# A change to a kernel

A Trainium2 kernel in raw Bass. Each change is traced through the code before it is run; then its result is given, and at the end why.

## The inputs

From the reference program:

~~~python
kernel_name = 'mk_gnn_preln_d1_gnn_r16_14283c'
_drawn_inputs = setup_inputs
def setup_inputs(seed: int=0):
    np.random.seed(seed)
    _w = jnp.asarray
    def _rec_inputs():
        import jax
        import jax.numpy as jnp
        _gk = jax.random.key(seed)
        x = -0.000202 + 1 * jax.random.normal(jax.random.fold_in(_gk, 1), (6250, 128), jnp.float32)
        src = jax.random.randint(jax.random.fold_in(_gk, 2), (200000,), 0, 6250, jnp.int32)
        dst = jnp.minimum((6250 * jax.random.uniform(jax.random.fold_in(_gk, 3), (200000,)) ** 2.0).astype(jnp.int32), 99999)
        _o = jnp.argsort(dst, stable=True)
        src = src[_o]
        dst = dst[_o]
        return (x, src, dst)
    x, src, dst = _rec_inputs()
    def _L0_gnn_setup():
        import jax, jax.numpy as jnp
        import numpy as np
        N = 3125
        E = 50000
        DIN = 128
        H = 256
        DOUT = 128
        NEG_SLOPE = 0.01
        def _lin(key, din, dout):
            return jax.random.normal(key, (din, dout), jnp.float32) * (1.0 / np.sqrt(din))
        def _sage_conv(x, src, dst, Wl, bl, Wr):
            agg = jax.ops.segment_max(x[src], dst, num_segments=x.shape[0])
            agg = jnp.where(jnp.isfinite(agg), agg, 0.0)
            return agg @ Wl + bl + x @ Wr
        key = jax.random.key(seed)
        ks = jax.random.split(key, 10)
        return {'x': jax.random.normal(ks[0], (N, DIN), jnp.float32), 'edge_index': jax.random.randint(ks[1], (2, E), 0, N, dtype=jnp.int64), 'Wl1': _lin(ks[2], DIN, H), 'bl1': jnp.zeros((H,), jnp.float32), 'Wr1': _lin(ks[3], DIN, H), 'Wl2': _lin(ks[4], H, H), 'bl2': jnp.zeros((H,), jnp.float32), 'Wr2': _lin(ks[5], H, H), 'Wl3': _lin(ks[6], H, DOUT), 'bl3': jnp.zeros((DOUT,), jnp.float32), 'Wr3': _lin(ks[7], H, DOUT)}
    _L0_gnn_all = _L0_gnn_setup()
    _L0_gnn_in = {k: v for k, v in _L0_gnn_all.items() if k in ('Wl1', 'bl1', 'Wr1', 'Wl2', 'bl2', 'Wr2', 'Wl3', 'bl3', 'Wr3')}
    del _L0_gnn_all
    return {'x': x, 'src': src, 'dst': dst, 'L0_gnn_Wl1': _L0_gnn_in['Wl1'], 'L0_gnn_bl1': _L0_gnn_in['bl1'], 'L0_gnn_Wr1': _L0_gnn_in['Wr1'], 'L0_gnn_Wl2': _L0_gnn_in['Wl2'], 'L0_gnn_bl2': _L0_gnn_in['bl2'], 'L0_gnn_Wr2': _L0_gnn_in['Wr2'], 'L0_gnn_Wl3': _L0_gnn_in['Wl3'], 'L0_gnn_bl3': _L0_gnn_in['bl3'], 'L0_gnn_Wr3': _L0_gnn_in['Wr3']}
def setup_inputs(seed=0):
    import zlib
    import numpy as np
    out = dict(_drawn_inputs(seed))
    spreads = {'L0_gnn_bl1': (0.0, 0.27), 'L0_gnn_bl2': (0.0, 0.1), 'L0_gnn_bl3': (0.0, 0.285)}
    factors = {}
    for name, (base, spread) in spreads.items():
        noise = np.random.default_rng([zlib.crc32(name.encode()), seed]).standard_normal(out[name].shape)
        drawn = base * np.exp(spread * noise) if base else spread * noise
        out[name] = jnp.asarray(drawn.astype(out[name].dtype))
    for name, factor in factors.items():
        out[name] = (out[name] * factor).astype(out[name].dtype)
    return out
~~~

## The kernel

This version passes the check below. Parts that the changes do not touch are left out, as marked.

~~~python
from contextlib import ExitStack
import concourse.bass as bass
from concourse import mybir
ALU = mybir.AluOpType
ACT = mybir.ActivationFunctionType
AXIS = mybir.AxisListType
F32 = mybir.dt.float32
BF16 = mybir.dt.bfloat16
I32 = mybir.dt.int32
U32 = mybir.dt.uint32
P = 128
LANE_BITS = 7
BLOCKS = 9
BLOCK_COLS = 6
RING_COLS = BLOCKS * BLOCK_COLS
TAIL_TILES = 10
STORES = 5
BANKS = 3
STEP_PAIRS = RING_COLS // 2
BLOCK_PAIRS = BLOCK_COLS // 2
PRIMED = BANKS
ACT_TILES = 8
DMA = 16
LOWEST = -3.4028234663852886e38
TOP_EXPONENT = 0x7F000000
SLOPE = 0.01
EPS = 1e-5
NO_NODE = 1 << 20
def gnn_program(nc, x, src, dst, weights, out):
    NODES, F_IN = x.shape
    COLS = src.shape[1]
    TILES = NODES // P
    STEPS = -(-COLS // RING_COLS)
    LAST = COLS - (STEPS - 1) * RING_COLS
    TAIL_STEPS = TILES // TAIL_TILES
    PAIRS = TILES // 2
    assert TILES % TAIL_TILES == 0
    assert PAIRS < STEPS
    shapes = [wl.shape for wl, _, _ in weights]
    F_MAX = max(max(s) for s in shapes)
    KC_MAX = F_MAX // P
    LOG_ROWS = P * COLS + 1
    SCANS = COLS + 1
    LAST_PAIRS = -(-LAST // 2)
    LIFTS = (STEPS - 1) * STEP_PAIRS + LAST_PAIRS
    STAGED = STEPS * BLOCKS
    assert STEP_PAIRS % BANKS == 0 and BLOCK_COLS % 2 == 0
    assert TILES % 2 == 0 and PAIRS % STORES == 0 and TILES < LAST
    def width(b, last):
        return max(0, min(BLOCK_COLS, LAST - b * BLOCK_COLS)) if last else BLOCK_COLS
    def used_blocks(last):
        return [b for b in range(BLOCKS) if width(b, last)]
    def pairs_before(b, last):
        return min(b * BLOCK_PAIRS, LAST_PAIRS) if last else b * BLOCK_PAIRS
    LANDED = [DMA * ((STEPS - 1) * BLOCK_COLS + width(b, True)) for b in range(BLOCKS)]
    LOGGED = [DMA * (STEPS - 1 + (width(b, True) > 0)) for b in range(BLOCKS)]
    tables = [nc.dram_tensor(f"features_{l}", (NODES, s[0]), F32).ap() for l, s in enumerate(shapes)]
    widths = sorted({s[0] for s in shapes})
    logs = {w: nc.dram_tensor(f"running_max_log_{w}", (LOG_ROWS, w), F32).ap() for w in widths}
    with ExitStack() as ctx:
        def sb(name, shape, dt=F32):
            return ctx.enter_context(nc.sbuf_tensor(name, shape, dt))
        def ps(name, shape, dt=F32):
            return ctx.enter_context(nc.psum_tensor(name, shape, dt))
        def sem(name):
            return ctx.enter_context(nc.semaphore(name))
        ring = sb("ring", [P, RING_COLS * F_MAX])
# ... lines 68 to 70 left out
        HOT = P + TILES
        HOT_WORDS = RING_COLS * HOT // 2
        assert second >= TILES * F_IN and second + max(TILES * F_IN, HOT_WORDS) <= RING_COLS * F_MAX
        hot = ring[:, second:second + HOT_WORDS].bitcast(BF16).rearrange("p (c h) -> p c h", h=HOT)
        own = sb("own", [P, TILES * F_MAX])
        src_t = sb("src_t", [P, STEPS * RING_COLS], I32)
        dst_t = sb("dst_t", [P, COLS], I32)
        restart = sb("restart", [P, COLS])
        dst_lane = sb("dst_lane", [P, COLS], BF16)
        dst_tile = sb("dst_tile", [P, COLS], BF16)
        index_stage = sb("index_stage", [P, BLOCKS, BLOCK_COLS], I32)
# ... lines 82 to 91 left out
        ident = sb("ident", [P, P])
# ... lines 93 to 112 left out
        ends = sb("ends", [P, TILES])
# ... lines 114 to 120 left out
        carry_scan = sb("carry_scan", [P, KC_MAX, P])
        incoming = sb("incoming", [P, KC_MAX, P])
        patch = sb("patch", [P, F_MAX])
        turn_ps = [ps(f"turn_ps{b}", [P, 512]) for b in range(3)]
        mm_ps = [ps(f"mm_ps{b}", [P, 512]) for b in range(3)]
        hist_ps = turn_ps[2]
        carry_ps = ps("carry_ps", [P, 512])
        back_ps = ps("back_ps", [P, 512])
        scan_ps = [mm_ps[2], carry_ps, back_ps]
        lane_ps = turn_ps[1][:, 0:P]
        x_loaded = [sem(f"x_loaded{s}") for s in range(TAIL_STEPS)]
        edges_loaded, weights_loaded = sem("edges_loaded"), sem("weights_loaded")
# ... lines 133 to 136 left out
        h0_done, h0_stored, empty_stored = sem("h0_done"), sem("h0_stored"), sem("empty_stored")
        join_diag, join_spread = sem("join_diag"), sem("join_spread")
        index_staged, gathers_open = sem("index_staged"), sem("gathers_open")
        landed = [sem(f"landed{b}") for b in range(BLOCKS)]
        scan_done = sem("scan_done")
        logged = [sem(f"logged{b}") for b in range(BLOCKS)]
        lifted = sem("lifted")
        hot_ready, hot_used = sem("hot_ready"), [sem(f"hot_used{b}") for b in range(BLOCKS)]
        count_ready, count_spread, ends_step = sem("count_ready"), sem("count_spread"), sem("ends_step")
        in_loaded = [sem(f"in_loaded{b}") for b in range(2)]
# ... lines 147 to 149 left out
            sem("carry_turned"), sem("join_step"), sem("incoming_ready"), sem("incoming_turned"))
        patch_landed, patched, patch_stored = sem("patch_landed"), sem("patched"), sem("patch_stored")
        ends_open = sem("ends_open")
        end_landed = [sem(f"end_landed{t}") for t in range(TILES)]
        agg_turned, mask_done, guard_open, agg_done = (
            sem("agg_turned"), sem("mask_done"), sem("guard_open"), sem("agg_done"))
        z_ready, sum_done, scaled, leaked, h_done = (
            sem("z_ready"), sem("sum_done"), sem("scaled"), sem("leaked"), sem("h_done"))
        agg_zeroed = sem("agg_zeroed")
        h_stored = [sem(f"h_stored{k}") for k in range(STORES)]
        residual_loaded = sem("residual_loaded")
        BINS = NODES + 1
        SLOTS = BINS + P
        next_row = nc.dram_tensor("sort_next_row", (SLOTS, 1), F32).ap()
        sorted_src = nc.dram_tensor("sorted_src", (P * COLS, 1), I32).ap()
        sorted_dst = nc.dram_tensor("sorted_dst", (P * COLS, 1), I32).ap()
# ... lines 166 to 171 left out
        order_checked, order_summed, unsorted_known = (
            sem("order_checked"), sem("order_summed"), sem("unsorted_known"))
# ... lines 174 to 180 left out
        LAYERS = len(shapes)
        CONSTS = 14
        PREP = 14
        ENDS = 7
        N_WEIGHTS = 3 * LAYERS * DMA
        PER_OUT = PAIRS // STORES * DMA
        def log_block(l, step, b, columns):
            w = shapes[l][0]
            body = logs[w][0:P * COLS, :].rearrange("(p c) f -> p (c f)", p=P)
            return body[:, bass.ds((step * BLOCKS + b) * (BLOCK_COLS * w), columns * w)]
        block = ctx.enter_context(nc.Block())
        @block.gpsimd
        def _(pool):
# ... lines 194 to 247 left out
            for l, (w, _n) in enumerate(shapes):
# ... lines 249 to 253 left out
                def gather(i, first, last):
                    for b in used_blocks(last):
                        pool.wait_ge(index_staged, i * BLOCKS + (STAGED * l + b + 1))
                        if not first:
                            pool.wait_ge(logged[b], i * DMA + LOGGED[b] * l)
                        pool.sem_inc(gathers_open, 1)
                        for u in range(width(b, last)):
                            c = b * BLOCK_COLS + u
                            pool.indirect_dma_start(
                                ring[:, c * w:(c + 1) * w], None, tables[l],
                                bass.IndirectOffsetOnAxis(
                                    ap=index_stage[:, b, u:u + 1].bitcast(U32), axis=0),
                            ).then_inc(landed[b], DMA)
# ... lines 267 to 269 left out
                    gather(i, False, False)
                gather(STEPS - 1, False, True)
                for b in range(BLOCKS):
                    pool.wait_ge(logged[b], LOGGED[b] * (l + 1))
                pool.wait_ge(prep_done, PREP)
                pool.indirect_dma_start(
                    patch[:, 0:w], None, logs[w],
# ... lines 277 to 287 left out
                for t in range(TILES):
                    pool.indirect_dma_start(
                        ring[:, t * w:(t + 1) * w], None, logs[w],
                        bass.IndirectOffsetOnAxis(ap=end_row[:, t:t + 1].bitcast(U32), axis=0),
                    ).then_inc(end_landed[t], DMA)
        @block.vector
        def _(dve):
            dve.memset(ones[:, :], 1.0).then_inc(const_done, 1)
            dve.memset(eps[:, :], EPS).then_inc(const_done, 1)
            dve.memset(zero_tiles[:, :], 0.0).then_inc(const_done, 1)
            if COLS < STEPS * RING_COLS:
# ... lines 299 to 401 left out
                dve.wait_ge(sort_done, 6 * DMA)
            def stage_first_step():
                for b in range(BLOCKS):
                    dve.tensor_copy(index_stage[:, b, :], src_t[:, b * BLOCK_COLS:(b + 1) * BLOCK_COLS]
                                    ).then_inc(index_staged, 1)
            stage_first_step()
            dve.tensor_scalar(restart[:, :].bitcast(I32), dst_t[:, :], P - 1, None,
                              ALU.bitwise_and).then_inc(prep_done, 1)
            dve.wait_ge(prep_done, 1)
            dve.tensor_copy(dst_lane[:, :], restart[:, :].bitcast(I32)).then_inc(prep_done, 1)
# ... lines 412 to 414 left out
            dve.wait_ge(prep_done, 3)
            dve.tensor_copy(dst_tile[:, :], restart[:, :].bitcast(I32)).then_inc(prep_done, 1)
            dve.tensor_copy(cols[:, 0:1], dst_t[:, 0:1]).then_inc(prep_done, 1)
            dve.wait_ge(prep_done, 5)
            dve.tensor_scalar(restart[:, :], dst_t[:, :], cols[:, 0:1], None, ALU.is_equal).then_inc(prep_done, 1)
            dve.tensor_tensor(cols[:, 2:3], dst_t[:, 0:1], prev_last[:, :], ALU.is_equal).then_inc(prep_done, 1)
            dve.wait_ge(prep_done, 7)
# ... lines 422 to 437 left out
            for l, (w, n) in enumerate(shapes):
                kc = w // P
                def slot(c):
                    return scan_ps[c // 2 % BANKS][:, c % 2 * w:(c % 2 + 1) * w]
                def make_hot(i, b, wd):
                    dve.wait_ge(hot_used[b], i + 1)
                    at = bass.ds(i * RING_COLS + b * BLOCK_COLS, wd)
                    cols_b = slice(b * BLOCK_COLS, b * BLOCK_COLS + wd)
                    dve.tensor_tensor(hot[:, cols_b, 0:P],
                                      lane_ps.unsqueeze(1).to_broadcast([P, wd, P]),
                                      dst_lane[:, at].unsqueeze(2).to_broadcast([P, wd, P]),
                                      ALU.is_equal).then_inc(hot_ready, 1)
                    dve.tensor_tensor(hot[:, cols_b, P:HOT],
                                      lane_ps[:, 0:TILES].unsqueeze(1).to_broadcast([P, wd, TILES]),
                                      dst_tile[:, at].unsqueeze(2).to_broadcast([P, wd, TILES]),
                                      ALU.is_equal).then_inc(hot_ready, 1)
                def scan_step(i, last):
                    for b in used_blocks(last):
                        if l == 0:
                            make_hot(i, b, width(b, last))
                        dve.wait_ge(landed[b], i * (DMA * BLOCK_COLS) + (LANDED[b] * l + DMA * width(b, last)))
                        for u in range(width(b, last)):
                            c = b * BLOCK_COLS + u
                            if c % 2 == 0:
                                dve.wait_ge(lifted, i * STEP_PAIRS + (LIFTS * l + c // 2 + 1))
                            dve.wait_ge(scan_done, i * RING_COLS + (SCANS * l + c + 1))
                            dve.scalar_tensor_tensor(
                                out=slot(c), in0=slot(c - 1 if c else RING_COLS - 1),
                                scalar=restart[:, bass.ds(i * RING_COLS + c, 1)],
                                in1=ring[:, c * w:(c + 1) * w], op0=ALU.add, op1=ALU.max).then_inc(scan_done, 1)
                dve.wait_ge(const_done, CONSTS)
                if l == 0:
                    dve.wait_ge(h0_stored, DMA * TAIL_STEPS)
                else:
                    dve.wait_ge(lifted, LIFTS * l + PRIMED)
                dve.memset(slot(RING_COLS - 1), 0.0).then_inc(scan_done, 1)
                with dve.Fori(0, STEPS - 1) as i:
                    scan_step(i, False)
                scan_step(STEPS - 1, True)
                if l == 0:
                    dve.wait_ge(count_ready, 1)
                    dve.tensor_copy(count[:, :], hist_ps[:, 0:TILES]).then_inc(ends_step, 1)
# ... lines 480 to 510 left out
                def mask(q):
                    b = q % 3
                    dve.wait_ge(agg_turned, PAIRS * l + q + 1)
                    dve.tensor_scalar(finite[b][:, 0:2 * w], turn_ps[b][:, 0:2 * w].bitcast(I32),
                                      TOP_EXPONENT, TOP_EXPONENT, ALU.bitwise_and, ALU.bitwise_xor
                                      ).then_inc(mask_done, 1)
# ... lines 517 to 523 left out
                def add_own(q):
                    b = q % 3
                    dve.wait_ge(z_ready, PAIRS * l + q + 1)
                    dve.tensor_tensor(z_sum[b][:, 0:2 * n], mm_ps[b][:, 0:2 * n],
                                      own[:, q * 2 * n:(q + 1) * 2 * n], ALU.add).then_inc(sum_done, 1)
# ... lines 529 to 562 left out
        def _(pe):
            for b in range(BLOCKS):
                pe.sem_inc(hot_used[b], 1)
            pe.wait_ge(order_checked, 3)
            pe.matmul(back_ps[:, 0:1], ones[:, :], cols[:, 5:6], start=True, stop=True).then_inc(order_summed, 1)
            pe.wait_ge(join_diag, 2)
            for f in range(2):
                mm = pe.matmul(carry_ps[:, f * P:(f + 1) * P], ones[:, :], diag[:, f, :],
                               start=True, stop=True)
            mm.then_inc(join_spread, 1)
            pe.wait_ge(weights_loaded, N_WEIGHTS)
            for l, (w, n) in enumerate(shapes):
# ... lines 575 to 581 left out
                def own_project(j, p):
                    pe.wait_ge(in_copied, j * 2 + (TILES * l + p + 1))
                    for c in range(kc):
                        pe.matmul(mm_ps[p][:, 0:n], h_turned[p][:, c, :], wr_sb[l][:, c, :],
                                  start=(c == 0), stop=False)
                    pe.matmul(mm_ps[p][:, 0:n], ones[0:1, :], b_sb[l][:, :],
                              start=False, stop=True).then_inc(own_mm, 1)
                def own_pair(j):
                    for p in range(2):
                        own_turn(j, p)
                        own_project(j, p)
                def histogram(i, b, last):
                    pe.wait_ge(hot_ready, i * (2 * BLOCKS) + 2 * (b + 1))
                    for u in range(width(b, last)):
                        c = b * BLOCK_COLS + u
                        mm = pe.matmul(hist_ps[:, 0:TILES], hot[:, c, 0:P], hot[:, c, P:HOT],
                                       start=False, stop=False, skip_group_check=True)
                    mm.then_inc(hot_used[b], 1)
# ... lines 600 to 622 left out
                else:
                    with pe.Fori(0, PAIRS) as i:
                        own_pair(i)
                pe.wait_ge(lifted, LIFTS * (l + 1) + PRIMED)
                for c in range(kc):
                    turn = pe.transpose(carry_ps[:, c * P:(c + 1) * P],
                                        ring[:, (LAST - 1) * w + c * P:(LAST - 1) * w + (c + 1) * P], ident[:, :])
# ... lines 630 to 634 left out
                def turn_pair(q):
                    b = q % 3
                    if q >= 3:
                        pe.wait_ge(agg_done, PAIRS * l + q - 2)
                    for t in range(2):
                        k = 2 * q + t
                        pe.wait_ge(end_landed[k], DMA * (l + 1))
                        for c in range(kc):
                            turn = pe.transpose(turn_ps[b][:, t * w + c * P:t * w + (c + 1) * P],
                                                ring[:, k * w + c * P:k * w + (c + 1) * P], ident[:, :])
                    turn.then_inc(agg_turned, 1)
# ... lines 646 to 665 left out
        def _(act):
            def deviation(s):
                t = slice(s * TAIL_TILES, (s + 1) * TAIL_TILES)
                act.wait_ge(var_done, TAIL_TILES * (s + 1))
                nc.scalar.activation(std[:, t], mean_var[:, t, 1], ACT.Sqrt, bias=eps[:, 0:1]).then_inc(std_done, 1)
            act.sem_inc(lifted, PRIMED)
            act.wait_ge(const_done, CONSTS)
            deviation(0)
            for s in range(TAIL_STEPS):
# ... lines 675 to 682 left out
            for l, (w, n) in enumerate(shapes):
# ... lines 684 to 688 left out
                if l == LAYERS - 1:
                    act.dma_start(own[:, TILES * n:TILES * (n + F_IN)].rearrange("p (t f) -> p t f", f=F_IN),
                                  x.rearrange("(t p) f -> p t f", p=P)).then_inc(residual_loaded, DMA)
                def load(tile, p):
                    act.dma_start(h_in[p][:, 0:w], tables[l][bass.ds(tile * P, P), :]).then_inc(in_loaded[p], DMA)
                def lift(i, b, last):
                    for j in range(pairs_before(b, last), pairs_before(b + 1, last)):
                        c, wd = 2 * j, min(2, LAST - 2 * j) if last else 2
                        act.wait_ge(scan_done, i * RING_COLS + (SCANS * l + 1 + min(c + wd + 1, LAST if last else 1 << 20)))
                        nc.scalar.activation(ring[:, c * w:(c + wd) * w], scan_ps[j % BANKS][:, 0:wd * w],
                                             ACT.Copy).then_inc(lifted, 1)
                def stage(i, b, last):
                    if last:
                        if l < LAYERS - 1:
                            nc.scalar.activation(index_stage[:, b, :],
                                                 src_t[:, b * BLOCK_COLS:(b + 1) * BLOCK_COLS],
                                                 ACT.Copy).then_inc(index_staged, 1)
                    else:
                        nc.scalar.activation(
                            index_stage[:, b, :],
                            src_t[:, bass.ds(i * RING_COLS + (RING_COLS + b * BLOCK_COLS), BLOCK_COLS)],
                            ACT.Copy).then_inc(index_staged, 1)
                def keep_turned(j, p, more):
                    act.wait_ge(in_turned, j * 2 + (TILES * l + p + 1))
                    nc.scalar.activation(h_turned[p][:, :, :].rearrange("p c m -> p (c m)")[:, 0:w],
                                         turn_ps[0][:, 0:w], ACT.Copy).then_inc(in_copied, 1)
                    if more:
                        load(j * 2 + (p + 2), p)
                def keep_own(j, p):
                    act.wait_ge(own_mm, j * 2 + (TILES * l + p + 1))
                    act.wait_ge(weights_loaded, N_WEIGHTS)
                    nc.scalar.activation(own[:, bass.ds(j * (2 * n) + p * n, n)], mm_ps[p][:, 0:n],
                                         ACT.Copy).then_inc(own_done, 1)
                def lift_step(i, last, own_tiles, more):
                    for b in used_blocks(last):
                        lift(i, b, last)
                        stage(i, b, last)
                        if own_tiles and b in (0, 4):
                            keep_turned(i, b // 4, more)
                        elif own_tiles and b in (2, 6):
                            keep_own(i, b // 4)
                load(0, 0)
                load(1, 1)
                with act.Fori(0, PAIRS - 1) as i:
                    lift_step(i, False, True, True)
                lift_step(PAIRS - 1, False, True, False)
                if STEPS - 1 > PAIRS:
                    with act.Fori(PAIRS, STEPS - 1) as i:
                        lift_step(i, False, False, False)
                lift_step(STEPS - 1, True, False, False)
                for q in range(PAIRS):
                    b = q % 3
                    act.wait_ge(z_ready, PAIRS * l + q + 1)
# ... lines 742 to 744 left out
                                         scale=SLOPE).then_inc(scaled, 1)
        @block.sync
        def _(sp):
            x_rows = x.rearrange("(t p) f -> p t f", p=P)
            h0_rows = tables[0].rearrange("(t p) f -> p t f", p=P)
            for s in range(TAIL_STEPS):
                t = slice(s * TAIL_TILES, (s + 1) * TAIL_TILES)
                sp.dma_start(x_all[:, t, :], x_rows[:, t, :]).then_inc(x_loaded[s], DMA)
                if s == 0:
                    sp.dma_start(dst_t[:, :], dst).then_inc(edges_loaded, DMA)
                    with nc.allow_non_contiguous_dma(reason="one word of each partition's run of edges"):
                        sp.dma_start(prev_last[1:P, :], dst[0:P - 1, COLS - 1:COLS]).then_inc(edges_loaded, DMA)
            sp.dma_start(src_t[:, 0:COLS], src).then_inc(edges_loaded, DMA)
            for l, (wl, bl, wr) in enumerate(weights):
                sp.dma_start(wr_sb[l][:, :, :], wr.rearrange("(c p) n -> p c n", p=P)).then_inc(weights_loaded, DMA)
                sp.dma_start(wl_sb[l][:, :, :], wl.rearrange("(c p) n -> p c n", p=P)).then_inc(weights_loaded, DMA)
                sp.dma_start(b_sb[l][:, :], bl.rearrange("(a n) -> a n", a=1)).then_inc(weights_loaded, DMA)
            sp.wait_ge(const_done, CONSTS)
            for w in widths:
                sp.dma_start(logs[w][P * COLS:LOG_ROWS, :], empty_row[:, 0:w]).then_inc(empty_stored, DMA)
            for s in range(TAIL_STEPS):
                t = slice(s * TAIL_TILES, (s + 1) * TAIL_TILES)
                sp.wait_ge(h0_done, ACT_TILES * (s + 1))
                sp.wait_ge(h0_rest_done, s + 1)
                sp.dma_start(h0_rows[:, t, :], h0_all[:, t, :]).then_inc(h0_stored, DMA)
            for l, (w, n) in enumerate(shapes):
                def log_step(i, last):
                    for b in used_blocks(last):
                        c, columns = b * BLOCK_COLS, width(b, last)
                        sp.wait_ge(lifted, i * STEP_PAIRS + (LIFTS * l + PRIMED + pairs_before(b + 1, last)))
                        sp.dma_start(log_block(l, i, b, columns), ring[:, c * w:(c + columns) * w]
                                     ).then_inc(logged[b], DMA)
                with sp.Fori(0, STEPS - 1) as i:
                    log_step(i, False)
                log_step(STEPS - 1, True)
                made = tables[l + 1] if l < LAYERS - 1 else out
                for q in range(PAIRS):
                    sp.wait_ge(h_done, PAIRS * l + q + 1)
                    rows = made[q * 2 * P:(q + 1) * 2 * P, :]
                    sp.dma_start(rows.rearrange("(t p) f -> p t f", p=P),
                                 h_out[q % STORES][:, 0:2 * n].rearrange("p (t f) -> p t f", f=n)
                                 ).then_inc(h_stored[q % STORES], DMA)
            for b in range(STORES):
                sp.wait_ge(h_stored[b], PER_OUT * LAYERS)
def kernel(**inputs):
    import numpy as np
    import concourse.bacc as bacc
    from concourse.bass_utils import run_bass_kernel_spmd
    x = np.ascontiguousarray(inputs["x"])
    nodes, features = x.shape
    edges = inputs["src"].shape[0]
    group = P * TAIL_TILES
    rows = -(-nodes // group) * group
    cols = -(-edges // P)
    def filled(a, size, fill):
        whole = np.full(size, fill, a.dtype)
        whole[:a.shape[0]] = a
        return whole.reshape(P, -1)
    x_rows = np.zeros((rows, features), x.dtype)
    x_rows[:nodes] = x
    arrays = {
        "x": x_rows,
        "src": filled(np.asarray(inputs["src"]), P * cols, 0),
        "dst": filled(np.asarray(inputs["dst"]), P * cols, NO_NODE),
    }
    layers = [f"L0_gnn_{part}{l}" for l in (1, 2, 3) for part in ("Wl", "bl", "Wr")]
    for name in layers:
        arrays[name] = np.ascontiguousarray(inputs[name])
    nc = bacc.Bacc("TRN2", target_bir_lowering=False, num_devices=1)
    given = {
        name: nc.dram_tensor(name, a.shape, mybir.dt.from_np(a.dtype), kind="ExternalInput").ap()
        for name, a in arrays.items()
    }
    out = nc.dram_tensor("out", (rows, arrays["L0_gnn_Wl3"].shape[1]), F32, kind="ExternalOutput").ap()
    weights = [tuple(given[name] for name in layers[3 * l:3 * l + 3]) for l in range(3)]
    gnn_program(nc, given["x"], given["src"], given["dst"], weights, out)
    r = run_bass_kernel_spmd(nc, [arrays], core_ids=[0])
    return r.results[0]["out"][:nodes]
~~~

## The check

Each version is built for the chip and then run in the instruction-level simulator with its race detector on. The run must end, and the outputs must be finite and agree with the reference within bounds. A version can fail by a data race, a semaphore race, a deadlock, NaN or inf, wrong values, a read of memory that it has not written, or a refusal by the build. The simulator fills memory that was never written with NaN and refuses most reads of bytes that still belong to an earlier tile.

## Change 1, to the kernel above

~~~diff
--- before.py
+++ after.py
@@ -10,15 +10,16 @@
 U32 = mybir.dt.uint32
 P = 128
 LANE_BITS = 7
-BLOCKS = 9
+BLOCKS = 10
 BLOCK_COLS = 6
-RING_COLS = BLOCKS * BLOCK_COLS
+ROW_COLS = 2
+POOL_COLS = BLOCKS * BLOCK_COLS
+RING_COLS = POOL_COLS + ROW_COLS
+ROWS_AT = (BLOCKS - 1) * BLOCK_COLS
+ROW_REGS = 16
 TAIL_TILES = 10
 STORES = 5
-BANKS = 3
-STEP_PAIRS = RING_COLS // 2
-BLOCK_PAIRS = BLOCK_COLS // 2
-PRIMED = BANKS
+PRIMED = BLOCK_COLS + ROW_COLS
 ACT_TILES = 8
 DMA = 16
 LOWEST = -3.4028234663852886e38
@@ -35,25 +36,25 @@
     TAIL_STEPS = TILES // TAIL_TILES
     PAIRS = TILES // 2
     assert TILES % TAIL_TILES == 0
-    assert PAIRS < STEPS
+    assert PAIRS == STEPS - 1 and P // ROW_REGS < BLOCKS
     shapes = [wl.shape for wl, _, _ in weights]
     F_MAX = max(max(s) for s in shapes)
     KC_MAX = F_MAX // P
     LOG_ROWS = P * COLS + 1
     SCANS = COLS + 1
-    LAST_PAIRS = -(-LAST // 2)
-    LIFTS = (STEPS - 1) * STEP_PAIRS + LAST_PAIRS
     STAGED = STEPS * BLOCKS
-    assert STEP_PAIRS % BANKS == 0 and BLOCK_COLS % 2 == 0
-    assert TILES % 2 == 0 and PAIRS % STORES == 0 and TILES < LAST
+    assert TILES % 2 == 0 and PAIRS % STORES == 0 and LAST <= ROWS_AT
     def width(b, last):
         return max(0, min(BLOCK_COLS, LAST - b * BLOCK_COLS)) if last else BLOCK_COLS
+    def first_col(b):
+        return b * BLOCK_COLS + (ROW_COLS if b == BLOCKS - 1 else 0)
+    def logged_cols(b, last):
+        return (ROWS_AT, BLOCK_COLS + ROW_COLS) if b == BLOCKS - 1 else (b * BLOCK_COLS, width(b, last))
     def used_blocks(last):
         return [b for b in range(BLOCKS) if width(b, last)]
-    def pairs_before(b, last):
-        return min(b * BLOCK_PAIRS, LAST_PAIRS) if last else b * BLOCK_PAIRS
     LANDED = [DMA * ((STEPS - 1) * BLOCK_COLS + width(b, True)) for b in range(BLOCKS)]
     LOGGED = [DMA * (STEPS - 1 + (width(b, True) > 0)) for b in range(BLOCKS)]
+    LOGGED_FROM = [DMA * (b == BLOCKS - 1) for b in range(BLOCKS)]
     tables = [nc.dram_tensor(f"features_{l}", (NODES, s[0]), F32).ap() for l, s in enumerate(shapes)]
     widths = sorted({s[0] for s in shapes})
     logs = {w: nc.dram_tensor(f"running_max_log_{w}", (LOG_ROWS, w), F32).ap() for w in widths}
@@ -121,12 +122,15 @@
         carry_scan = sb("carry_scan", [P, KC_MAX, P])
         incoming = sb("incoming", [P, KC_MAX, P])
         patch = sb("patch", [P, F_MAX])
+        row_in = [sb(f"row_in{e}", [P, F_MAX]) for e in range(ROW_COLS)]
+        row_cols = sb("row_cols", [P, STEPS * ROW_COLS])
+        row_list = sb("row_list", [STEPS * ROW_COLS, P], I32)
+        row_next = [sb(f"row_next{e}", [1, P], I32) for e in range(ROW_COLS)]
         turn_ps = [ps(f"turn_ps{b}", [P, 512]) for b in range(3)]
         mm_ps = [ps(f"mm_ps{b}", [P, 512]) for b in range(3)]
         hist_ps = turn_ps[2]
         carry_ps = ps("carry_ps", [P, 512])
         back_ps = ps("back_ps", [P, 512])
-        scan_ps = [mm_ps[2], carry_ps, back_ps]
         lane_ps = turn_ps[1][:, 0:P]
         x_loaded = [sem(f"x_loaded{s}") for s in range(TAIL_STEPS)]
         edges_loaded, weights_loaded = sem("edges_loaded"), sem("weights_loaded")
@@ -140,7 +144,11 @@
         landed = [sem(f"landed{b}") for b in range(BLOCKS)]
         scan_done = sem("scan_done")
         logged = [sem(f"logged{b}") for b in range(BLOCKS)]
-        lifted = sem("lifted")
+        row_cols_ready, rows_turned, row_list_made = sem("row_cols_ready"), sem("rows_turned"), sem("row_list_made")
+        row_list_stored = sem("row_list_stored")
+        row_list_loaded = [sem(f"row_list_loaded{e}") for e in range(ROW_COLS)]
+        rows_open = sem("rows_open")
+        rows_landed = [[sem(f"rows_landed{l}_{e}") for e in range(ROW_COLS)] for l in range(len(shapes))]
         hot_ready, hot_used = sem("hot_ready"), [sem(f"hot_used{b}") for b in range(BLOCKS)]
         count_ready, count_spread, ends_step = sem("count_ready"), sem("count_spread"), sem("ends_step")
         in_loaded = [sem(f"in_loaded{b}") for b in range(2)]
@@ -150,7 +158,7 @@
             sem("carry_turned"), sem("join_step"), sem("incoming_ready"), sem("incoming_turned"))
         patch_landed, patched, patch_stored = sem("patch_landed"), sem("patched"), sem("patch_stored")
         ends_open = sem("ends_open")
-        end_landed = [sem(f"end_landed{t}") for t in range(TILES)]
+        end_landed = [sem(f"end_landed{q}") for q in range(PAIRS)]
         agg_turned, mask_done, guard_open, agg_done = (
             sem("agg_turned"), sem("mask_done"), sem("guard_open"), sem("agg_done"))
         z_ready, sum_done, scaled, leaked, h_done = (
@@ -158,6 +166,7 @@
         agg_zeroed = sem("agg_zeroed")
         h_stored = [sem(f"h_stored{k}") for k in range(STORES)]
         residual_loaded = sem("residual_loaded")
+        row_lists = nc.dram_tensor("row_lists", (STEPS * ROW_COLS, P), I32).ap()
         BINS = NODES + 1
         SLOTS = BINS + P
         next_row = nc.dram_tensor("sort_next_row", (SLOTS, 1), F32).ap()
@@ -184,10 +193,23 @@
         ENDS = 7
         N_WEIGHTS = 3 * LAYERS * DMA
         PER_OUT = PAIRS // STORES * DMA
-        def log_block(l, step, b, columns):
+        def log_block(l, step, c, columns):
             w = shapes[l][0]
             body = logs[w][0:P * COLS, :].rearrange("(p c) f -> p (c f)", p=P)
-            return body[:, bass.ds((step * BLOCKS + b) * (BLOCK_COLS * w), columns * w)]
+            return body[:, bass.ds(step * (RING_COLS * w) + c * w, columns * w)]
+        ROW_LISTS = STEPS
+        FULL_ROWS = P * DMA
+        def list_step(engine, e, step, l):
+            engine.dma_start(row_next[e][:, :], row_lists[bass.ds(step * ROW_COLS + e, 1), :]
+                             ).then_inc(row_list_loaded[e], DMA)
+        def fetch_rows(engine, regs, e, g, l):
+            w = shapes[l][0]
+            engine.load(regs, row_next[e][0:1, g * ROW_REGS:(g + 1) * ROW_REGS])
+            for k in range(ROW_REGS):
+                p = g * ROW_REGS + k
+                node = engine.snap(regs[k], min_val=0, max_val=NODES - 1)
+                engine.dma_start(row_in[e][p:p + 1, 0:w], tables[l][bass.ds(node, 1), :]
+                                 ).then_inc(rows_landed[l][e], DMA)
         block = ctx.enter_context(nc.Block())
         @block.gpsimd
         def _(pool):
@@ -255,10 +277,12 @@
                     for b in used_blocks(last):
                         pool.wait_ge(index_staged, i * BLOCKS + (STAGED * l + b + 1))
                         if not first:
-                            pool.wait_ge(logged[b], i * DMA + LOGGED[b] * l)
+                            pool.wait_ge(logged[b], i * DMA + (LOGGED[b] * l + LOGGED_FROM[b]))
+                        if b == BLOCKS - 1:
+                            pool.wait_ge(logged[0], i * DMA + (LOGGED[0] * l + DMA))
                         pool.sem_inc(gathers_open, 1)
                         for u in range(width(b, last)):
-                            c = b * BLOCK_COLS + u
+                            c = first_col(b) + u
                             pool.indirect_dma_start(
                                 ring[:, c * w:(c + 1) * w], None, tables[l],
                                 bass.IndirectOffsetOnAxis(
@@ -270,7 +294,7 @@
                     gather(i, False, False)
                 gather(STEPS - 1, False, True)
                 for b in range(BLOCKS):
-                    pool.wait_ge(logged[b], LOGGED[b] * (l + 1))
+                    pool.wait_ge(logged[b], LOGGED[b] * (l + 1) + LOGGED_FROM[b])
                 pool.wait_ge(prep_done, PREP)
                 pool.indirect_dma_start(
                     patch[:, 0:w], None, logs[w],
@@ -289,9 +313,10 @@
                     pool.indirect_dma_start(
                         ring[:, t * w:(t + 1) * w], None, logs[w],
                         bass.IndirectOffsetOnAxis(ap=end_row[:, t:t + 1].bitcast(U32), axis=0),
-                    ).then_inc(end_landed[t], DMA)
+                    ).then_inc(end_landed[t // 2], DMA)
         @block.vector
         def _(dve):
+            dve.sem_inc(scan_done, PRIMED)
             dve.memset(ones[:, :], 1.0).then_inc(const_done, 1)
             dve.memset(eps[:, :], EPS).then_inc(const_done, 1)
             dve.memset(zero_tiles[:, :], 0.0).then_inc(const_done, 1)
@@ -402,9 +427,12 @@
                 dve.wait_ge(sort_done, 6 * DMA)
             def stage_first_step():
                 for b in range(BLOCKS):
-                    dve.tensor_copy(index_stage[:, b, :], src_t[:, b * BLOCK_COLS:(b + 1) * BLOCK_COLS]
+                    dve.tensor_copy(index_stage[:, b, :], src_t[:, first_col(b):first_col(b) + BLOCK_COLS]
                                     ).then_inc(index_staged, 1)
             stage_first_step()
+            dve.tensor_copy(row_cols[:, :].rearrange("p (s e) -> p s e", e=ROW_COLS),
+                            src_t[:, :].rearrange("p (s c) -> p s c", c=RING_COLS)[:, :, ROWS_AT:ROWS_AT + ROW_COLS]
+                            ).then_inc(row_cols_ready, 1)
             dve.tensor_scalar(restart[:, :].bitcast(I32), dst_t[:, :], P - 1, None,
                               ALU.bitwise_and).then_inc(prep_done, 1)
             dve.wait_ge(prep_done, 1)
@@ -415,6 +443,8 @@
             dve.wait_ge(prep_done, 3)
             dve.tensor_copy(dst_tile[:, :], restart[:, :].bitcast(I32)).then_inc(prep_done, 1)
             dve.tensor_copy(cols[:, 0:1], dst_t[:, 0:1]).then_inc(prep_done, 1)
+            dve.wait_ge(rows_turned, 1)
+            dve.tensor_copy(row_list[:, :], back_ps[0:STEPS * ROW_COLS, 0:P]).then_inc(row_list_made, 1)
             dve.wait_ge(prep_done, 5)
             dve.tensor_scalar(restart[:, :], dst_t[:, :], cols[:, 0:1], None, ALU.is_equal).then_inc(prep_done, 1)
             dve.tensor_tensor(cols[:, 2:3], dst_t[:, 0:1], prev_last[:, :], ALU.is_equal).then_inc(prep_done, 1)
@@ -438,11 +468,12 @@
             for l, (w, n) in enumerate(shapes):
                 kc = w // P
                 def slot(c):
-                    return scan_ps[c // 2 % BANKS][:, c % 2 * w:(c % 2 + 1) * w]
-                def make_hot(i, b, wd):
+                    return ring[:, c * w:(c + 1) * w]
+                def make_hot(i, b, last):
+                    c, wd = logged_cols(b, last)
                     dve.wait_ge(hot_used[b], i + 1)
-                    at = bass.ds(i * RING_COLS + b * BLOCK_COLS, wd)
-                    cols_b = slice(b * BLOCK_COLS, b * BLOCK_COLS + wd)
+                    at = bass.ds(i * RING_COLS + c, wd)
+                    cols_b = slice(c, c + wd)
                     dve.tensor_tensor(hot[:, cols_b, 0:P],
                                       lane_ps.unsqueeze(1).to_broadcast([P, wd, P]),
                                       dst_lane[:, at].unsqueeze(2).to_broadcast([P, wd, P]),
@@ -451,29 +482,42 @@
                                       lane_ps[:, 0:TILES].unsqueeze(1).to_broadcast([P, wd, TILES]),
                                       dst_tile[:, at].unsqueeze(2).to_broadcast([P, wd, TILES]),
                                       ALU.is_equal).then_inc(hot_ready, 1)
-                def scan_step(i, last):
+                def scan(i, c, rows):
+                    dve.wait_ge(scan_done, i * RING_COLS + (SCANS * l + PRIMED + c + 1))
+                    dve.scalar_tensor_tensor(
+                        out=slot(c), in0=slot(c - 1 if c else RING_COLS - 1),
+                        scalar=restart[:, bass.ds(i * RING_COLS + c, 1)],
+                        in1=rows, op0=ALU.add, op1=ALU.max).then_inc(scan_done, 1)
+                def stage(i, b):
+                    dve.tensor_copy(index_stage[:, b, :],
+                                    src_t[:, bass.ds(i * RING_COLS + (RING_COLS + first_col(b)), BLOCK_COLS)]
+                                    ).then_inc(index_staged, 1)
+                def scan_step(i, last, more):
                     for b in used_blocks(last):
                         if l == 0:
-                            make_hot(i, b, width(b, last))
+                            make_hot(i, b, last)
+                        if b == BLOCKS - 1:
+                            dve.wait_ge(logged[b], i * DMA + (LOGGED[b] * l + LOGGED_FROM[b]))
+                            for e in range(ROW_COLS):
+                                dve.wait_ge(rows_landed[l][e], i * FULL_ROWS + FULL_ROWS)
+                                scan(i, ROWS_AT + e, row_in[e][:, 0:w])
                         dve.wait_ge(landed[b], i * (DMA * BLOCK_COLS) + (LANDED[b] * l + DMA * width(b, last)))
+                        if more:
+                            stage(i, b)
                         for u in range(width(b, last)):
-                            c = b * BLOCK_COLS + u
-                            if c % 2 == 0:
-                                dve.wait_ge(lifted, i * STEP_PAIRS + (LIFTS * l + c // 2 + 1))
-                            dve.wait_ge(scan_done, i * RING_COLS + (SCANS * l + c + 1))
-                            dve.scalar_tensor_tensor(
-                                out=slot(c), in0=slot(c - 1 if c else RING_COLS - 1),
-                                scalar=restart[:, bass.ds(i * RING_COLS + c, 1)],
-                                in1=ring[:, c * w:(c + 1) * w], op0=ALU.add, op1=ALU.max).then_inc(scan_done, 1)
+                            scan(i, first_col(b) + u, slot(first_col(b) + u))
+                    if last and l < LAYERS - 1:
+                        for b in range(BLOCKS):
+                            dve.tensor_copy(index_stage[:, b, :],
+                                            src_t[:, first_col(b):first_col(b) + BLOCK_COLS]
+                                            ).then_inc(index_staged, 1)
                 dve.wait_ge(const_done, CONSTS)
                 if l == 0:
                     dve.wait_ge(h0_stored, DMA * TAIL_STEPS)
-                else:
-                    dve.wait_ge(lifted, LIFTS * l + PRIMED)
                 dve.memset(slot(RING_COLS - 1), 0.0).then_inc(scan_done, 1)
                 with dve.Fori(0, STEPS - 1) as i:
-                    scan_step(i, False)
-                scan_step(STEPS - 1, True)
+                    scan_step(i, False, True)
+                scan_step(STEPS - 1, True, False)
                 if l == 0:
                     dve.wait_ge(count_ready, 1)
                     dve.tensor_copy(count[:, :], hist_ps[:, 0:TILES]).then_inc(ends_step, 1)
@@ -563,8 +607,12 @@
         def _(pe):
             for b in range(BLOCKS):
                 pe.sem_inc(hot_used[b], 1)
+            pe.sem_inc(logged[BLOCKS - 1], LOGGED_FROM[BLOCKS - 1])
             pe.wait_ge(order_checked, 3)
             pe.matmul(back_ps[:, 0:1], ones[:, :], cols[:, 5:6], start=True, stop=True).then_inc(order_summed, 1)
+            pe.wait_ge(row_cols_ready, 1)
+            pe.wait_ge(unsorted_known, 1)
+            pe.transpose(back_ps[0:STEPS * ROW_COLS, 0:P], row_cols[:, :], ident[:, :]).then_inc(rows_turned, 1)
             pe.wait_ge(join_diag, 2)
             for f in range(2):
                 mm = pe.matmul(carry_ps[:, f * P:(f + 1) * P], ones[:, :], diag[:, f, :],
@@ -592,8 +640,8 @@
                         own_project(j, p)
                 def histogram(i, b, last):
                     pe.wait_ge(hot_ready, i * (2 * BLOCKS) + 2 * (b + 1))
-                    for u in range(width(b, last)):
-                        c = b * BLOCK_COLS + u
+                    first, columns = logged_cols(b, last)
+                    for c in range(first, first + columns):
                         mm = pe.matmul(hist_ps[:, 0:TILES], hot[:, c, 0:P], hot[:, c, P:HOT],
                                        start=False, stop=False, skip_group_check=True)
                     mm.then_inc(hot_used[b], 1)
@@ -623,7 +671,7 @@
                 else:
                     with pe.Fori(0, PAIRS) as i:
                         own_pair(i)
-                pe.wait_ge(lifted, LIFTS * (l + 1) + PRIMED)
+                pe.wait_ge(scan_done, SCANS * (l + 1) + PRIMED)
                 for c in range(kc):
                     turn = pe.transpose(carry_ps[:, c * P:(c + 1) * P],
                                         ring[:, (LAST - 1) * w + c * P:(LAST - 1) * w + (c + 1) * P], ident[:, :])
@@ -636,9 +684,9 @@
                     b = q % 3
                     if q >= 3:
                         pe.wait_ge(agg_done, PAIRS * l + q - 2)
+                    pe.wait_ge(end_landed[q], 2 * DMA * (l + 1))
                     for t in range(2):
                         k = 2 * q + t
-                        pe.wait_ge(end_landed[k], DMA * (l + 1))
                         for c in range(kc):
                             turn = pe.transpose(turn_ps[b][:, t * w + c * P:t * w + (c + 1) * P],
                                                 ring[:, k * w + c * P:k * w + (c + 1) * P], ident[:, :])
@@ -668,7 +716,7 @@
                 t = slice(s * TAIL_TILES, (s + 1) * TAIL_TILES)
                 act.wait_ge(var_done, TAIL_TILES * (s + 1))
                 nc.scalar.activation(std[:, t], mean_var[:, t, 1], ACT.Sqrt, bias=eps[:, 0:1]).then_inc(std_done, 1)
-            act.sem_inc(lifted, PRIMED)
+            regs = [act.alloc_register(f"act_row{k}") for k in range(ROW_REGS)]
             act.wait_ge(const_done, CONSTS)
             deviation(0)
             for s in range(TAIL_STEPS):
@@ -691,23 +739,6 @@
                                   x.rearrange("(t p) f -> p t f", p=P)).then_inc(residual_loaded, DMA)
                 def load(tile, p):
                     act.dma_start(h_in[p][:, 0:w], tables[l][bass.ds(tile * P, P), :]).then_inc(in_loaded[p], DMA)
-                def lift(i, b, last):
-                    for j in range(pairs_before(b, last), pairs_before(b + 1, last)):
-                        c, wd = 2 * j, min(2, LAST - 2 * j) if last else 2
-                        act.wait_ge(scan_done, i * RING_COLS + (SCANS * l + 1 + min(c + wd + 1, LAST if last else 1 << 20)))
-                        nc.scalar.activation(ring[:, c * w:(c + wd) * w], scan_ps[j % BANKS][:, 0:wd * w],
-                                             ACT.Copy).then_inc(lifted, 1)
-                def stage(i, b, last):
-                    if last:
-                        if l < LAYERS - 1:
-                            nc.scalar.activation(index_stage[:, b, :],
-                                                 src_t[:, b * BLOCK_COLS:(b + 1) * BLOCK_COLS],
-                                                 ACT.Copy).then_inc(index_staged, 1)
-                    else:
-                        nc.scalar.activation(
-                            index_stage[:, b, :],
-                            src_t[:, bass.ds(i * RING_COLS + (RING_COLS + b * BLOCK_COLS), BLOCK_COLS)],
-                            ACT.Copy).then_inc(index_staged, 1)
                 def keep_turned(j, p, more):
                     act.wait_ge(in_turned, j * 2 + (TILES * l + p + 1))
                     nc.scalar.activation(h_turned[p][:, :, :].rearrange("p c m -> p (c m)")[:, 0:w],
@@ -719,23 +750,27 @@
                     act.wait_ge(weights_loaded, N_WEIGHTS)
                     nc.scalar.activation(own[:, bass.ds(j * (2 * n) + p * n, n)], mm_ps[p][:, 0:n],
                                          ACT.Copy).then_inc(own_done, 1)
-                def lift_step(i, last, own_tiles, more):
-                    for b in used_blocks(last):
-                        lift(i, b, last)
-                        stage(i, b, last)
-                        if own_tiles and b in (0, 4):
-                            keep_turned(i, b // 4, more)
-                        elif own_tiles and b in (2, 6):
-                            keep_own(i, b // 4)
+                def rows_step(i, more):
+                    act.wait_ge(scan_done, i * RING_COLS + (SCANS * l + PRIMED + 1 - BLOCK_COLS))
+                    act.wait_ge(row_list_loaded[1], i * DMA + DMA * (ROW_LISTS * l + 1))
+                    act.sem_inc(rows_open, 1)
+                    for g in range(P // ROW_REGS):
+                        fetch_rows(act, regs, 1, g, l)
+                        if g in (1, 5):
+                            keep_turned(i, g // 4, more)
+                        elif g in (3, 7):
+                            keep_own(i, g // 4)
+                    list_step(act, 1, i + 1, l)
+                if l == 0:
+                    act.wait_ge(row_list_stored, DMA)
+                else:
+                    act.wait_ge(row_list_loaded[1], DMA * ROW_LISTS * l)
+                list_step(act, 1, 0, l)
                 load(0, 0)
                 load(1, 1)
-                with act.Fori(0, PAIRS - 1) as i:
-                    lift_step(i, False, True, True)
-                lift_step(PAIRS - 1, False, True, False)
-                if STEPS - 1 > PAIRS:
-                    with act.Fori(PAIRS, STEPS - 1) as i:
-                        lift_step(i, False, False, False)
-                lift_step(STEPS - 1, True, False, False)
+                with act.Fori(0, STEPS - 2) as i:
+                    rows_step(i, True)
+                rows_step(STEPS - 2, False)
                 for q in range(PAIRS):
                     b = q % 3
                     act.wait_ge(z_ready, PAIRS * l + q + 1)
@@ -745,6 +780,7 @@
                                          scale=SLOPE).then_inc(scaled, 1)
         @block.sync
         def _(sp):
+            regs = [sp.alloc_register(f"sp_row{k}") for k in range(ROW_REGS)]
             x_rows = x.rearrange("(t p) f -> p t f", p=P)
             h0_rows = tables[0].rearrange("(t p) f -> p t f", p=P)
             for s in range(TAIL_STEPS):
@@ -768,15 +804,35 @@
                 sp.wait_ge(h0_rest_done, s + 1)
                 sp.dma_start(h0_rows[:, t, :], h0_all[:, t, :]).then_inc(h0_stored, DMA)
             for l, (w, n) in enumerate(shapes):
-                def log_step(i, last):
-                    for b in used_blocks(last):
-                        c, columns = b * BLOCK_COLS, width(b, last)
-                        sp.wait_ge(lifted, i * STEP_PAIRS + (LIFTS * l + PRIMED + pairs_before(b + 1, last)))
-                        sp.dma_start(log_block(l, i, b, columns), ring[:, c * w:(c + columns) * w]
-                                     ).then_inc(logged[b], DMA)
+                def log(i, b, last):
+                    c, columns = logged_cols(b, last)
+                    read_by = c + columns + (b < (used_blocks(True)[-1] if last else BLOCKS - 1))
+                    sp.wait_ge(scan_done, i * RING_COLS + (SCANS * l + PRIMED + 1 + read_by))
+                    sp.dma_start(log_block(l, i, c, columns), ring[:, c * w:(c + columns) * w]
+                                 ).then_inc(logged[b], DMA)
+                def rows_step(i):
+                    sp.wait_ge(row_list_loaded[0], i * DMA + DMA * (ROW_LISTS * l + 1))
+                    sp.sem_inc(rows_open, 1)
+                    for b in range(BLOCKS):
+                        if b < P // ROW_REGS:
+                            fetch_rows(sp, regs, 0, b, l)
+                        if b == P // ROW_REGS - 1:
+                            list_step(sp, 0, i + 1, l)
+                        log(i, b, False)
+                if l == 0:
+                    sp.wait_ge(row_list_made, 1)
+                    sp.dma_start(row_lists, row_list[:, :]).then_inc(row_list_stored, DMA)
+                    sp.wait_ge(row_list_stored, DMA)
+                    sp.wait_ge(h0_stored, DMA * TAIL_STEPS)
+                else:
+                    sp.wait_ge(row_list_loaded[0], DMA * ROW_LISTS * l)
+                    for b in range(STORES):
+                        sp.wait_ge(h_stored[b], PER_OUT * l)
+                list_step(sp, 0, 0, l)
                 with sp.Fori(0, STEPS - 1) as i:
-                    log_step(i, False)
-                log_step(STEPS - 1, True)
+                    rows_step(i)
+                for b in used_blocks(True):
+                    log(STEPS - 1, b, True)
                 made = tables[l + 1] if l < LAYERS - 1 else out
                 for q in range(PAIRS):
                     sp.wait_ge(h_done, PAIRS * l + q + 1)
@@ -786,6 +842,8 @@
                                  ).then_inc(h_stored[q % STORES], DMA)
             for b in range(STORES):
                 sp.wait_ge(h_stored[b], PER_OUT * LAYERS)
+            for e in range(ROW_COLS):
+                sp.wait_ge(row_list_loaded[e], DMA * ROW_LISTS * LAYERS)
 def kernel(**inputs):
     import numpy as np
     import concourse.bacc as bacc
~~~

### Trace

1. Hunks in order.
 - Constants: `BLOCKS` 10, `RING_COLS` 62, `ROWS_AT` 54, `PRIMED` 8.
 - Asserts and helpers: `first_col`, `logged_cols`, `LOGGED_FROM`.
 - New SBUF `row_in`, `row_cols`, `row_list`, `row_next`; `scan_ps` goes.
 - Semaphores: `lifted` goes, row semaphores come, `end_landed` is halved to 25.
 - DRAM `row_lists`; `log_block` takes a column; helpers `list_step`, `fetch_rows`.
 - Pool: block 9 gathers columns 56..61 and gains waits.
 - DVE: primes `scan_done`, builds the row lists, scans inside `ring`, does the staging.
 - PE: primes `logged[9]`, transposes `row_cols` into `back_ps`; the histogram covers 8 columns in block 9; the carry waits on `scan_done`.
 - ACT: lift and stage go, `rows_step` comes.
 - SP: row fetches between the logs.

2. Sizes. 6250 nodes pad to 6400, so TILES = 50 and PAIRS = 25. COLS = 1563, STEPS = 26, LAST = 1563 - 25*62 = 13. The asserts hold: 25 == 25, 128//16 = 8 < 10, 13 <= 54. The last step uses blocks 0, 1, 2 with widths 6, 6, 1. `HOT_WORDS` = 62*178/2 = 5518. `second` is defined in lines left out; its assert has 15872 words to fit in. SBUF grows by about 12 KB (ring 8192, `row_in` 2048, lists about 1.7 KB); the total cannot be formed.

3. Scan chain. `scan` waits `i*62 + SCANS*l + 8 + c + 1`. Before column c the semaphore holds 8 primed, 1 memset and 62i + c scans, which agrees. For i=0, c=0 the wait is 9, so the memset of slot 61 is complete. For i=25, c=12 it is 1571, and the layer ends at 1572 = SCANS + 8, the value PE awaits. In-place `in1` and `out` are the same elements, all operands start at partition 0, and fp32 scalars suit the op.

4. Can a gather overwrite a slot still to be read? `log(i,b)` waits `read_by` = c + columns + 1 for b < 9, so column 6 has read slot 5 before block 0 is logged, and column 54 has read slot 53 before block 8 is. Slot 61 is read by column 0 of the next step; for that, block 9 also waits `logged[0]` at `i*DMA + LOGGED[0]*l + DMA`, whose log needs scan 6 of step i. At i=0 the same wait protects the memset. Slots 54 and 55 are rewritten by DVE after `dve.wait_ge(logged[b], ...)`. Each overwrite has its wait.

5. `logged[9]` has two incrementers: 16 from PE, then SP's DMAs. Could the first wait for 16 be met by a log? `log(0,9)` needs scans 54..61, which follow that wait on DVE, so only PE can meet it. At i=1 the threshold is 32, needing both. LOGGED[9] = 400, so layer 1 starts at 416 = 16 + 25*16. Blocks 3..8 likewise have 400 and no last log; blocks 0..2 have 416.

6. Staging. The first step gives 10 and `stage(0..24)` gives 250: 260 = STAGED. The last step adds 10 for the next layer unless it is the final layer. Gather i awaits `i*10 + 260*l + b + 1`, which agrees. `stage` overwrites `index_stage[b]` only after `landed[b]` of step i, so the indices have been consumed. `LANDED` for block 2 is 16*(150+1) and the last wait is 25*96+16, the same value.

7. Row buffers, e=0. SP fetches groups 0..7 between logs 0..7. Step i's fetch follows `log(i-1,9)`, which awaited all 62 scans, so `row_in[0]` has been read. e=1: ACT waits `i*62 + SCANS*l + 8 + 1 - 6`, exactly after column 55 of step i-1. At i=0 that is 3, met by the priming; for l=1 it is 1567, after step 24's column 55 (1555). 128 rows times 16 is 2048, and the scan awaits the full `i*2048 + 2048`, largest 51200. The Trainium skill on DMA warns that partial counts of shared semaphores prove nothing; here only the full total is awaited, and the next batch starts after that scan.

8. Row lists. `row_cols` picks columns 54 and 55 of each step, [128,52]; the transpose gives [52,128] in `back_ps`, within its bank. Node numbers are exact in fp32. DVE copies to `row_list` after `rows_turned`, SP stores after `row_list_made`, and ACT waits `row_list_stored`. Per layer one `list_step` for 0 and 25 more make 26 = ROW_LISTS, and row indices reach 51. Each `list_step` into `row_next` follows all eight loads on that engine's queue.

9. Is `back_ps` free for this? PE awaits `unsorted_known` before overwriting the order sum; its incrementer is left out. Are `ident` and the zeroed tail of `src_t` complete by then? The tail columns 1604 and 1605 enter `row_cols`, and `ident` enters the transpose, both before the printed `const_done` wait on DVE. Lines 299 to 401 are left out, so the ordering there cannot be closed. It is the weakest place.

10. Deadlock. Could SP's logs block rows the scan needs? `log(i,7)` needs only column 48, and all e=0 rows are issued before `log(i,8)`, which needs column 54. ACT's `keep_turned` needs PE, whose histograms need `make_hot(i,9)` at most, issued before the row waits. Pool stops at block 9 for `log(i,0)`, which needs blocks 0 and 1 already gathered. No cycle appears. The loads reach tile 49 in `keep_turned(23,1,True)`; PE's loop between lines 600 and 622 is left out.

11. The removed `TILES < LAST`: the end gathers write columns 0..49, now including column 12 that PE transposes for the carry. The printed names run carry_turned, join_step, incoming_ready, incoming_turned, patched, patch_stored, and the end gathers follow the patch on the pool queue. A patch that carries the incoming value follows the transposes; lines 277 to 287, which would close this, are left out. SP's reads are closed by the pool's waits on every `logged[b]`.

12. Histogram: `make_hot` and `histogram` both take (54, 8) for block 9 and two increments per block, 20 per step; `hot_used` agrees. `end_landed[q]` waits 32 per layer for two gathers. `log_block` offsets by `step*62*w + c*w`, so log rows keep the edge order.

13. Tables for layer l: SP waits all `h_stored` at `PER_OUT*l`. ACT's equivalent, also needed by `load(0,0)`, lies in lines 684 to 688, left out. PE's carry writes to `carry_ps` follow the last scan, and DVE's earlier read of `join_spread` precedes it.

14. Weighing. No printed count disagrees and no overwrite lacks a wait. The riskiest new access is the block 9 gather over slot 61, closed by the added `logged[0]` wait. What remains is unseen: when `ident` is ready for the early transpose, and the patch chain before the end gathers. The forecast is a pass, with a race as the chief alternative.

Verdict before the run: it passes the check (chance of passing: 74 in 100).

### Result

The version passed the check. It also gave the right result on a Trainium2 chip.

## Why change 1 passed

A near version failed with a semaphore race:

~~~text
SemaphoreRace: The program ends on core 0 but no engine of the core is ordered after these semaphore increments. Wait for each on core 0 before the program ends (a plain Pool drain also waits for Pool's own DMAs):
  semaphore $148 row_list_loaded0: SP (I-15612) (incremented it to 1248)
  semaphore $149 row_list_loaded1: Activation (I-12346) (incremented it to 1248)
~~~

From that version to this one:

~~~diff
--- before.py
+++ after.py
@@ -843,4 +843,6 @@
             for b in range(STORES):
                 sp.wait_ge(h_stored[b], PER_OUT * LAYERS)
+            for e in range(ROW_COLS):
+                sp.wait_ge(row_list_loaded[e], DMA * ROW_LISTS * LAYERS)
 def kernel(**inputs):
     import numpy as np
~~~

The completion count of the list loads is where it could most easily break. `rows_step(24)` still issues `list_step(..., i + 1, l)`, loading list 25 although no printed step fetches rows from it. Each layer therefore makes 26 loads per semaphore, 416 increments. The highest wait inside layer l is 24*16 + 16*(26*l + 1) = 400 + 416*l. In layers 0 and 1 the surplus load is covered by the next layer's opening wait, `DMA * ROW_LISTS * l`. After layer 2 nothing follows: the last wait is for 1232, while the load raises the count to 1248.

The near version ended there. Its message names both semaphores, with the SP and Activation increments "to 1248" that no engine is ordered after. The added lines `sp.wait_ge(row_list_loaded[e], DMA * ROW_LISTS * LAYERS)` wait for 16*26*3 = 1248 on each, and they are all that differs. The rule, that such increments must be waited for before the program ends, comes from the message.

Inside the loop the new overwrites of `ring` are kept apart by printed waits. The gather into slots 56..61 follows `logged[0]`, whose log needs column 6, and column 0 has read slot 61 by then.

The trace in hindsight. The forecast was right. Steps 3 to 8 carried it by matching the scan, log, staging and row counts. Step 8 counts 26 list loads but never asks who awaits the last one; step 1 omits the closing `row_list_loaded` waits, the very lines the near run turns on.

Step 7 is false in "step 24's column 55 (1555)": 8 + 1 + 24*62 + 56 = 1553. The wait for 1567 still covers it. Step 14's "No printed count disagrees" still holds, since the code's counts agree; the trace's own figure was off.

Steps 9 to 11 and 13 rested partly on left-out lines: readiness of `ident` and the `src_t` tail, PE's loop, the patch chain, the table waits and the `join_spread` reader. The pass leaves no reported race or wrong value from them.

To carry over. When a prefetch loop issues one load more than it consumes, compare the semaphore's final total with the largest wait after it in the last layer as well, since a next layer's opening wait covers only the earlier ones.
